# A change to a kernel

A Trainium2 kernel in Tile for eight cores. Each change is traced through the code before it is run; then its result is given, and at the end why.

## The inputs

From the reference program:

~~~python
kernel_name = 'mk_adj_ffn_d2_adj_r2_7f5fae'
~~~

The reference program's inputs, by name, type and shape, before any split over the cores:

~~~text
x: bfloat16 [4096, 128]
adj: bfloat16 [4096, 4096]
L0_gnn_W: bfloat16 [128, 128]
L0_gnn_B: bfloat16 [128]
L0_ffn_W_ih: bfloat16 [512, 128]
L0_ffn_W_hh: bfloat16 [512, 128]
L0_ffn_b_ih: bfloat16 [512]
L0_ffn_b_hh: bfloat16 [512]
L0_ffn_W_lin: bfloat16 [2, 128]
L0_ffn_b_lin: bfloat16 [2]
L0_ffn_fw_att: bfloat16 [1, 128]
L0_ffn_bw_att: bfloat16 [1, 128]
L1_gnn_neigh_W: bfloat16 [128, 128]
L1_gnn_lin_W: bfloat16 [128, 256]
L1_ffn_ln1_w: bfloat16 [128]
L1_ffn_ln2_w: bfloat16 [128]
L1_ffn_wq: bfloat16 [128, 128]
L1_ffn_wk: bfloat16 [64, 128]
L1_ffn_wv: bfloat16 [64, 128]
L1_ffn_wo: bfloat16 [128, 128]
L1_ffn_router_w: bfloat16 [8, 128]
L1_ffn_w1: bfloat16 [8, 341, 128]
L1_ffn_w2: bfloat16 [8, 128, 341]
L1_ffn_w3: bfloat16 [8, 341, 128]
~~~

## The kernel

This version passes the check below. Parts that the changes do not touch are left out, as marked.

~~~python
import numpy as np
import ml_dtypes
from concourse import mybir
import concourse.bass as bass
F32 = mybir.dt.float32
BF = mybir.dt.bfloat16
F16 = mybir.dt.float16
I32 = mybir.dt.int32
AF = mybir.ActivationFunctionType
OP = mybir.AluOpType
AX = mybir.AxisListType
T = 4096
L = 64
K = 8
W0 = 576
NW = W0 + 512
PADV = W0 // 8
TOL = 2.0 ** -7
NE, HID = 8, 341
DBG = None
def input_shard_spec():
    return {}
def _rope_consts():
    inv = 1.0 / 10000.0 ** (np.arange(0, 32, 2, dtype=np.float32) / 32)
    fr = np.outer(np.arange(T, dtype=np.float32), inv)
    emb = np.concatenate([fr, fr], axis=-1).astype(np.float32)
    out = np.zeros((8, 2, 128, 512), np.float32)
    for r in range(8):
        for b in (0, 64):
            out[r, 0, b:b + 32] = np.cos(emb[r::8]).T
            out[r, 1, b:b + 32] = np.sin(emb[r::8]).T
    return out
def _mask_const():
    a = np.arange(128)
    m = np.zeros((8, 128, 8, 128), np.float32)
    for r in range(8):
        for k in range(8):
            ok = (a[None, :] < a[:, None]) | ((a[None, :] == a[:, None]) & (k <= r))
            m[r, :, k, :] = np.where(ok, 0.0, -1e30)
    return m.astype(ml_dtypes.bfloat16)
def _rows_const():
    m = np.zeros((1, W0 + T), np.float32)
    m[:, :W0] = 1.0
    return m.astype(ml_dtypes.bfloat16)
def kernel(tc, ins, outs):
    nc = tc.nc
    out = outs[0]
    V, A, G, PE = nc.vector, nc.scalar, nc.gpsimd, nc.tensor
    GROUPS = [list(range(8))]
    pid = nc.partition_id()
    rope_d = nc.inline_tensor(_rope_consts(), "rope_tab")
    mask_d = nc.inline_tensor(_mask_const(), "mask_tab")
    rows_d = nc.inline_tensor(_rows_const(), "rows_tab")
    def allgather(dst, src):
        with tc.collective(replica_groups=GROUPS, shared_outs=[dst], sems=1) as cc:
            (recv,) = cc.sems
            cc.remote_dma_broadcast_einops(dst, src, remote_sem=recv, repeat="R p f -> S p R f")
            cc.wait_inc(recv, 16, acquire=[dst])
    def own(ap):
        return ap.rearrange("(q p r) f -> r p q f", p=128, r=8)[bass.ds(pid, 1)].rearrange("o p q f -> (o p) q f")
    def dump(t):
        with tc.sbuf_pool(name="dbg", bufs=1) as dp:
            ob = dp.tile([128, 4, 128], BF, name="dbgo")
            V.tensor_copy(ob[:], t)
            nc.sync.dma_start(out=out.rearrange("(q p r) f -> r p q f", p=128, r=8)[0], in_=ob[:])
    with tc.sbuf_pool(name="const", bufs=1) as cp:
        ident = cp.tile([128, 128], BF, name="ident")
        V.memset(ident[:], 0.0)
        G.affine_select(out=ident[:], in_=ident[:], pattern=[[-1, 128]], compare_op=OP.not_equal, fill=1.0, base=0, channel_multiplier=1)
        idf = cp.tile([128, 128], F32, name="idf")
        V.tensor_copy(idf[:], ident[:])
        id16 = cp.tile([128, 128], F16, name="id16")
        V.tensor_copy(id16[:], ident[:])
        neg2 = cp.tile([128, 1], F32, name="neg2")
        V.memset(neg2[:], -2.0)
        eps5 = cp.tile([128, 1], F32, name="eps5")
        V.memset(eps5[:], 1e-5)
        eps6 = cp.tile([128, 1], F32, name="eps6")
        V.memset(eps6[:], 1e-6)
        ones = cp.tile([128, 1], BF, name="ones")
        V.memset(ones[:], 1.0)
        onesf = cp.tile([128, 1], F32, name="onesf")
        V.memset(onesf[:], 1.0)
        aT = cp.tile([128, 32, 512], BF, name="aT")
        x1 = cp.tile([128, 4, 128], F32, name="x1")
        zT = cp.tile([128, 512], F16, name="zT")
        def tables(name):
            tc.keep_in_program_order(A.preload_act_table_set(name))
        def rsq(dst, src, eps):
            A.activation(dst, src, AF.Ln, bias=eps[:])
            A.activation(dst, dst, AF.Exp, scale=-0.5)
        def stats(wk, src):
            st = wk.tile([128, 4, 6], F32, name="st")
            mv = wk.tile([128, 4, 2], F32, name="mv")
            rs = wk.tile([128, 4, 1], F32, name="rs")
            for q in range(4):
                V.bn_stats(st[:, q, :], src[:, q, :])
                V.bn_aggr(mv[:, q, :], st[:, q, :])
            rsq(rs[:], mv[:, :, 1:2], eps5)
            return mv, rs
        def norm(dst, src, mv, rs):
            for q in range(4):
                V.tensor_scalar(dst[:, q, :], src[:, q, :], mv[:, q, 0:1], rs[:, q, :], OP.subtract, OP.mult)
        GO = (1, 0, 2, 3)
        whT = cp.tile([128, 4, 128], F16, name="whT")
        wiT = cp.tile([128, 4, 128], F16, name="wiT")
        bcol = cp.tile([128, 4], F32, name="bcol")
        kneg = cp.tile([1, 128], F16, name="kneg")
        V.memset(kneg[:], -30000.0)
        krow = cp.tile([1, W0], F16, name="krow")
        with tc.sbuf_pool(name="g0", bufs=1) as gp, tc.sbuf_pool(name="g0w", bufs=3) as wk, \
                tc.psum_pool(name="g0t", bufs=2) as pt, tc.psum_pool(name="g0a", bufs=1) as pa:
            tables("natural_log_exp_and_others")
            xo = gp.tile([128, 4, 128], BF, name="xo")
# ... lines 115 to 117 left out
            for qq in range(4):
                t = gp.tile([128, 4, 1024], BF, name=f"adj{qq}")
                nc.sync.dma_start(out=t[:], in_=av[bass.ds(pid, 1), :, :, qq * 1024:(qq + 1) * 1024].rearrange("o p q c -> (o p) q c"))
                adv.append(t[:].rearrange("p q (m r) -> p q r m", r=8))
            Wg = gp.tile([128, 128], BF, name="Wg")
            nc.scalar.dma_start(out=Wg[:], in_=ins["L0_gnn_W"][:, :])
            Bb = gp.tile([128, 128], BF, name="Bb")
            nc.scalar.dma_start(out=Bb[:], in_=ins["L0_gnn_B"].rearrange("(o f) -> o f", o=1).to_broadcast([128, 128]))
            wih = gp.tile([128, 4, 128], BF, name="wih")
            nc.scalar.dma_start(out=wih[:], in_=ins["L0_ffn_W_ih"].rearrange("(g p) f -> p g f", p=128))
            whh = gp.tile([128, 4, 128], BF, name="whh")
            nc.scalar.dma_start(out=whh[:], in_=ins["L0_ffn_W_hh"].rearrange("(g p) f -> p g f", p=128))
            bb = gp.tile([128, 2, 4], BF, name="bb")
            nc.scalar.dma_start(out=bb[:, 0, :], in_=ins["L0_ffn_b_ih"].rearrange("(g p) -> p g", p=128))
            nc.scalar.dma_start(out=bb[:, 1, :], in_=ins["L0_ffn_b_hh"].rearrange("(g p) -> p g", p=128))
            krb = gp.tile([1, W0], BF, name="krb")
            nc.scalar.dma_start(out=krb[:], in_=rows_d[:, bass.ds(pid * 512, W0)])
            xn = gp.tile([128, 4, 129], F16, name="xn")
# ... lines 136 to 138 left out
            xna = gp.tile([128, 8, 516], F16, name="xna")
            with tc.collective(replica_groups=GROUPS, shared_outs=[xna[:]], sems=1) as cc:
                (recv,) = cc.sems
                cc.remote_dma_broadcast_einops(xna[:], xn[:].rearrange("p q f -> p (q f)"), remote_sem=recv, repeat="R p f -> S p R f")
                for a, g in enumerate(GO):
                    for src, dst in ((wih, wiT), (whh, whT)):
                        tp = pt.tile([128, 128], BF, name="tp")
# ... lines 146 to 150 left out
            wT = gp.tile([128, 32, 512], F16, name="wT")
            acc = [pa.tile([128, 129], F32, name=f"acc{q}") for q in range(4)]
            def gather(g):
                for u in range(2):
                    jt = 2 * g + u
                    for q in range(4):
                        PE.matmul(acc[q][:], wT[:, jt, q * 128:(q + 1) * 128], xna[:, jt % 8, (jt // 8) * 129:(jt // 8 + 1) * 129], start=(jt == 0), stop=(jt == 31))
            for g in range(16):
                ps = pt.tile([128, 2, 512], BF, name="tps")
# ... lines 160 to 166 left out
                m = wk.tile([128, 2, 512], BF, name="m")
                V.tensor_scalar(m[:], at, 1e-15, None, OP.max)
                y = wk.tile([128, 2, 512], F32, name="y")
                A.activation(y[:], m[:], AF.Ln)
                A.activation(y[:], y[:], AF.Exp, scale=-1.0)
                y2 = wk.tile([128, 2, 512], F32, name="y2")
                V.scalar_tensor_tensor(y2[:], y[:], 2.0, y[:], OP.subtract, OP.mult)
                ee = wk.tile([128, 2, 512], F16, name="ee")
                A.activation(ee[:], y2[:], AF.Exp, scale=-2.0, bias=neg2[:])
                mk = wk.tile([128, 2, 512], F16, name="mk")
# ... lines 177 to 182 left out
            for q in range(4):
                gs = wk.tile([128, 128], F16, name="gs")
                V.tensor_copy(gs[:], acc[q][:, 0:128])
                tp = pt.tile([128, 128], F16, name="tp")
                PE.transpose(tp[:], gs[:], id16[:])
                gT = wk.tile([128, 128], F16, name="gT")
                V.tensor_copy(gT[:], tp[:])
                t1 = wk.tile([128, 128], F32, name="t1")
                V.scalar_tensor_tensor(t1[:], Bb[:], acc[q][:, 128:129], xo[:, q, :], OP.mult, OP.add)
                mm = pa.tile([128, 128], F32, name=f"acc{q}")
                PE.matmul(mm[:], gT[:], Wg[:], start=True, stop=True)
                V.tensor_tensor(x1[:, q, :], mm[:], t1[:], OP.add)
            z = wk.tile([128, 4, 128], F16, name="z")
            mv, rs = stats(wk, x1)
            norm(z, x1, mv, rs)
            for q in range(4):
                tp = pt.tile([128, 128], F16, name="tp")
                PE.transpose(tp[:], z[:, q, :], id16[:])
                A.copy(zT[:, q * 128:(q + 1) * 128], tp[:])
        if DBG == "x1":
            dump(x1[:])
            return
        wlin = cp.tile([128, 2, 128], F16, name="wlin")
        fwbw = cp.tile([128, 2], F32, name="fwbw")
        thr = cp.tile([128, 1], F32, name="thr")
        nfw = cp.tile([128, 1], F32, name="nfw")
        cfb = cp.tile([128, 1], F32, name="cfb")
        linAT = cp.tile([128, 128], F16, name="linAT")
        wfold = cp.tile([128, 128], F16, name="wfold")
        ln1 = cp.tile([128, 1], F32, name="ln1")
        ln2 = cp.tile([128, 1], F32, name="ln2")
        wqT = cp.tile([128, 2, 2, 128], F16, name="wqT")
        wkT = cp.tile([128, 2, 128], F16, name="wkT")
        wvT = cp.tile([128, 64], F16, name="wvT")
        woT = cp.tile([128, 128], F16, name="woT")
        rwT = cp.tile([128, 8], F32, name="rwT")
        w1T = cp.tile([128, 8, 341], BF, name="w1T")
        w3T = cp.tile([128, 8, 341], BF, name="w3T")
        w2T = cp.tile([128, 8, 3, 128], BF, name="w2T")
        rdeg = cp.tile([128, 4], F32, name="rdeg")
        dgp = cp.tile([128, 4, 4], F32, name="dgp")
        cs = cp.tile([128, 2, 512], F32, name="cs")
        mkt = cp.tile([128, 8, 128], BF, name="mkt")
        id2 = cp.tile([128, 2, 128], BF, name="id2")
        def background(wl, pt, arrived):
            def later(**kw):
                tc.add_manual_dep(nc.sync.dma_start(**kw).ins, arrived.ins.name, mybir.DependencyInfo(mybir.DependencyClass.Sync, mybir.DependencyReason.DATA))
            def load(name, shape, src):
                t = wl.tile(shape, BF, name=name)
                later(out=t[:], in_=src)
                return t
# ... lines 234 to 247 left out
            for nm in ("L1_ffn_w1", "L1_ffn_w3"):
                t = wl.tile([128, 8, 3, 128], BF, name=nm)
                for s in range(3):
                    n = 128 if s < 2 else 85
                    later(out=t[0:n, :, s, :], in_=ins[nm][:, s * 128:s * 128 + n, :].rearrange("e p c -> p e c"))
                w13.append(t)
            w2 = load("w2", [128, 8, 341], ins["L1_ffn_w2"].rearrange("e c h -> c e h"))
            later(out=cs[:], in_=rope_d[bass.ds(pid, 1)].rearrange("o s p f -> p (o s) f"))
            later(out=mkt[:], in_=mask_d[bass.ds(pid, 1)].rearrange("o p r k -> p (o r) k"))
            linBT = wl.tile([128, 128], BF, name="linBT")
            wqt = wl.tile([128, 4, 32], F16, name="wqt")
            wkt = wl.tile([128, 2, 32], F16, name="wkt")
            wlf = wl.tile([128, 2], F32, name="wlf")
            on = wl.tile([128, 128], F32, name="on")
            def tr(dst, src, scale=None):
                n, m = src.shape
                tp = pt.tile([128, 2, 128], BF, name="btp")
                PE.transpose(tp[0:m, 0, 0:n], src, ident[0:n, 0:n])
                if scale is None:
                    return lambda: A.copy(dst, tp[0:m, 0, 0:n])
                return lambda: A.activation(dst, tp[0:m, 0, 0:n], AF.Copy, scale=scale)
# ... lines 269 to 285 left out
            def fold():
                tp = pt.tile([128, 128], F32, name="btp")
                PE.matmul(tp[:], neigh[:], linBT[:], start=True, stop=True)
                return lambda: A.copy(wfold[:], tp[:])
            def rot():
                for s in range(2):
                    b = 64 * s
                    for h in (0, 1):
                        G.tensor_copy(wqT[:, 0, h, b:b + 32], wqt[:, 2 * s + h, :])
                        G.tensor_scalar(wqT[:, 1, h, b:b + 16], wqt[:, 2 * s + h, 16:32], -1.0, None, OP.mult)
                        G.tensor_copy(wqT[:, 1, h, b + 16:b + 32], wqt[:, 2 * s + h, 0:16])
                    G.tensor_copy(wkT[:, 0, b:b + 32], wkt[:, s, :])
                    G.tensor_scalar(wkT[:, 1, b:b + 16], wkt[:, s, 16:32], -1.0, None, OP.mult)
                    G.tensor_copy(wkT[:, 1, b + 16:b + 32], wkt[:, s, 0:16])
            def up(t, dst, e, c):
                tp = pt.tile([128, 2, 128], BF, name="btp")
                for s in ((0, 1), (2,))[c]:
                    n = 128 if s < 2 else 85
                    PE.transpose(tp[:, s % 2, 0:n], t[0:n, e, s, :], ident[0:n, 0:n])
                if c:
                    return lambda: A.copy(dst[:, e, 256:341], tp[:, 0, 0:85])
                return lambda: A.copy(dst[:, e, 0:256], tp[:].rearrange("p s n -> p (s n)"))
            def down(e, c):
                tp = pt.tile([128, 2, 128], BF, name="btp")
                for s in ((0, 1), (2,))[c]:
                    n = 128 if s < 2 else 85
                    PE.transpose(tp[0:n, s % 2, :], w2[:, e, s * 128:s * 128 + n], ident[:])
                if c:
                    return lambda: A.copy(w2T[0:85, e, 2, :], tp[0:85, 0, :])
                return lambda: A.copy(w2T[:, e, 0:2, :], tp[:])
            def degree(q, c):
                dg = pt.tile([128, 1], F32, name="btp")
                for jt in range(8 * c, 8 * c + 8):
                    PE.matmul(dg[:], aT[:, jt, q * 128:(q + 1) * 128], ones[:], start=(jt == 8 * c), stop=(jt == 8 * c + 7))
                return lambda: A.copy(dgp[:, q, c:c + 1], dg[:])
            jobs = [small, lambda: tr(linAT[:], lin[:, 0:128]), lambda: tr(linBT[:], lin[:, 128:256]), fold,
                    lambda: tr(wqt[:].rearrange("c h d -> c (h d)"), wq[:], ln1[:]),
                    lambda: tr(wkt[:].rearrange("c h d -> c (h d)"), wk_[:], ln1[:]),
                    lambda: tr(wvT[:], wv[:], ln1[:]), lambda: tr(woT[:], wo[:]), lambda: tr(rwT[:], rw[:]), rot]
            for e in range(8):
                for c in range(2):
                    jobs += [lambda e=e, c=c: up(w13[0], w1T, e, c), lambda e=e, c=c: up(w13[1], w3T, e, c), lambda e=e, c=c: down(e, c)]
            jobs += [lambda q=q, c=c: degree(q, c) for q in range(4) for c in range(4)]
            return jobs
        x2 = cp.tile([128, 4, 128], F32, name="x2")
        with tc.sbuf_pool(name="ls", bufs=1) as lp, tc.sbuf_pool(name="lw", bufs=3) as wk:
            zall = lp.tile([128, 8, PADV + 512], F16, name="zall")
            G.memset(zall[:, :, 0:PADV], 0.0)
            allgather(zall[:, :, PADV:], zT[:])
            zw = lp.tile([128, PADV + 64, 8], F16, name="zw")
            arrived = V.tensor_copy(zw[:], zall[:, :, bass.ds(pid * 64, PADV + 64)].rearrange("p r v -> p v r"))
            zwf = zw[:].rearrange("p v r -> p (v r)")
            xp = lp.tile([128, 4, NW + L], F16, name="xp")
            def project(px, dst, src, g, n, early, i):
                ps = px.tile([128, 512], F32, name="xps")
                shut = g == 1 and early < W0
                PE.matmul(ps[:, 0:n], wiT[:, g, :], src, start=True, stop=True)
                if shut:
                    m = min(n, W0 - early)
                    PE.matmul(ps[:, 0:m], kneg[:], krow[:, early:early + m], start=False, stop=True, skip_group_check=True)
                if i % 2:
                    A.activation(dst, ps[:, 0:n], AF.Identity, bias=bcol[:, g:g + 1])
                else:
                    V.tensor_scalar(dst, ps[:, 0:n], bcol[:, g:g + 1], None, OP.add)
            with tc.psum_pool(name="lx", bufs=6) as px:
                for g in range(4):
                    for i, c in enumerate(range(0, NW, 512)):
                        n = min(512, NW - c)
                        project(px, xp[:, g, c:c + n], zwf[:, c:c + n], g, n, c, i + g)
            pk = lp.tile([128, 546], F16, name="pk")
            Hall = lp.tile([128, 512], F16, name="Hall")
            Hown = Hall[:].rearrange("p (k l) -> p k l", l=L)
            def local(pool, h, dst, hi, lo):
                ps = pool.tile([128, 512], F32, name="lds")
                for i in range(2):
                    PE.matmul(ps[:], wlin[:, i, :], h, start=(i == 0), stop=(i == 1))
                w = wk.tile([128, 512], F32, name="lw")
                V.scalar_tensor_tensor(w[:], ps[:], thr[:], h, OP.is_gt, OP.mult)
                inc = wk.tile([128, 512], F32, name="inc")
                V.tensor_tensor_scan(inc[:], w[:], w[:], 0.0, OP.add, OP.bypass)
                A.activation(w[:], w[:], AF.Copy, scale=nfw[:])
                V.tensor_copy(hi, inc[:, 511:512])
                V.tensor_tensor(lo, inc[:, 511:512], hi, OP.subtract)
                t = wk.tile([128, 512], F32, name="lt")
                V.scalar_tensor_tensor(t[:], h, 2.0, w[:], OP.mult, OP.add)
                V.scalar_tensor_tensor(dst, inc[:], cfb[:], t[:], OP.mult, OP.add)
            def steps(n, kk, Dd, c, h, xpv, hdst, note, ps2, pth, jobs=()):
                gs = 512 // (2 * kk)
                def preload(t):
                    b = (ps2.tile([128, gs, 1, kk], F32, name="pbf"), ps2.tile([128, gs, 2, kk], F32, name="pbi"), ps2.tile([128, gs, 1, kk], F32, name="pbo"))
                    m = min(gs, n - t)
                    for p, g0, g1 in ((b[0], 0, 1), (b[1], 1, 3), (b[2], 3, 4)):
                        PE.matmul(p[:, 0:m], id16[:], xpv(t, m)[:, :, g0:g1, :], start=True, stop=False, skip_group_check=True)
                    return b
                nxt = preload(0)
                for t in range(n):
                    s = t % gs
                    if s == 0:
                        cur, nxt = nxt, None
                    for p, k, g in ((cur[0], 0, 0), (cur[1], 0, 1), (cur[1], 1, 2), (cur[2], 0, 3)):
                        PE.matmul(p[:, s, k, :], whT[:, g, :], h, start=False, stop=True, skip_group_check=True)
                    if s == gs // 2 and t + gs - s < n:
                        nxt = preload(t + gs - s)
                    job = None
                    if t >= 40 and t % 4 == 2 and (t - 40) // 4 < len(jobs):
                        job = jobs[(t - 40) // 4]()
                    D0, D1 = Dd[t % 2]
                    F = wk.tile([128, kk], F32, name=f"F{kk}")
                    O = wk.tile([128, kk], F32, name=f"O{kk}")
                    A.activation(F[:], cur[0][:, s, 0, :], AF.Sigmoid)
                    A.activation(D0[:, :, 1], cur[1][:, s, 0, :], AF.Sigmoid)
                    A.activation(D1[:, :, 0], cur[1][:, s, 1, :], AF.Tanh)
                    A.activation(O[:], cur[2][:, s, 0, :], AF.Sigmoid)
                    V.tensor_tensor(D1[:, :, 1], F[:], c, OP.mult)
                    V.tensor_copy(wk.tile([128, 1], F32, name="scr")[:], D1[:, 0:1, 0])
                    C = wk.tile([128, kk, 2], F32, name=f"C{kk}")
                    V.tensor_tensor_scan(C[:].rearrange("p a b -> p (a b)"), D0[:].rearrange("p a b -> p (a b)"), D1[:].rearrange("p a b -> p (a b)"), 0.0, OP.mult, OP.add)
                    c = C[:, :, 1]
                    th = pth.tile([128, kk], F32, name="th")
                    A.activation(th[:], c, AF.Tanh)
                    if job is not None:
                        job()
                    h = hdst(t)
                    V.tensor_tensor(h, O[:], th[:], OP.mult)
                    note(t, c, h)
            def mkD(pool, kk):
                r = []
                for i in range(2):
                    D0 = pool.tile([128, kk, 2], F32, name=f"D0{i}{kk}")
                    D1 = pool.tile([128, kk, 2], F32, name=f"D1{i}{kk}")
                    V.memset(D0[:], 0.0)
                    V.memset(D1[:], 0.0)
                    r.append((D0, D1))
                return r
            c0 = lp.tile([128, K], F32, name="c0")
            V.memset(c0[:], 0.0)
            h0 = lp.tile([128, K], F16, name="h0")
            V.memset(h0[:], 0.0)
            def hdst(t):
                if t < W0:
                    return wk.tile([128, K], F16, name="hb")[:]
                return Hown[:, :, t - W0]
            def note(t, c, h):
                if t == W0 - 1:
                    G.tensor_copy(pk[:, 512:520], h)
                    G.tensor_copy(pk[:, 520:528], c)
                if t == W0 + L - 1:
                    G.tensor_copy(pk[:, 528:536], h)
                    V.tensor_copy(pk[:, 536:544], c)
            def win(v, t, gs, l, k):
                return v[:, :, t:t + l * k].rearrange("p g (k l) -> p l g k", l=l)[:, 0:gs, :, :]
# ... lines 437 to 442 left out
            pall = lp.tile([128, 8, 546], F16, name="pall")
            allgather(pall[:], pk[:])
            SH = lp.tile([128, 64], F16, name="SH")
            SS = lp.tile([128, 64], F32, name="SS")
            EH = lp.tile([128, 65], F16, name="EH")
            ES = lp.tile([128, 65], F32, name="ES")
            V.tensor_copy(SH[:], pall[:, :, 512:520])
            V.tensor_copy(SS[:], pall[:, :, 520:528])
            V.memset(EH[:, 0:1], 0.0)
            V.memset(ES[:, 0:1], 0.0)
            V.tensor_copy(EH[:, 1:65], pall[:, :, 528:536])
            V.tensor_copy(ES[:, 1:65], pall[:, :, 536:544])
            V.tensor_reduce(rdeg[:], dgp[:], AX.X, OP.add)
            V.tensor_scalar(rdeg[:], rdeg[:], 1.0, None, OP.add)
            V.reciprocal(rdeg[:], rdeg[:])
            flag = lp.tile([1, 1], I32, name="flag")
            def check(ps):
                d = wk.tile([128, 2, 64], F32, name="d")
                V.tensor_tensor(d[:, 0, :], EH[:, 0:64], SH[:], OP.subtract)
                V.tensor_tensor(d[:, 1, :], ES[:, 0:64], SS[:], OP.subtract)
                V.tensor_tensor(d[:], d[:], d[:], OP.mult)
                ds = wk.tile([128, 2], F32, name="ds")
                V.tensor_reduce(ds[:], d[:], AX.X, OP.add)
                PE.matmul(ps, onesf[:], ds[:], start=True, stop=True)
                e2 = wk.tile([1, 2], F32, name="e2")
                V.tensor_copy(e2[:], ps)
                V.tensor_scalar(e2[:, 1:2], e2[:, 1:2], 0.25, None, OP.mult)
                mx = wk.tile([1, 1], F32, name="mx")
                V.tensor_reduce(mx[:], e2[:], AX.X, OP.max)
                V.tensor_scalar(flag[:], mx[:], TOL * TOL * 63 * 128, None, OP.is_gt)
                return nc.values_load(flag[0:1, 0:1], min_val=0, max_val=1)
            if DBG == "mm":
                d = lp.tile([128, 4, 128], F32, name="dd")
# ... lines 476 to 482 left out
            with tc.psum_pool(name="pf", bufs=1) as pf:
                bad = check(pf.tile([1, 2], F32, name="pfs")[:])
            with tc.If(bad > 0):
                with tc.sbuf_pool(name="fb", bufs=1) as fp:
                    xpa = fp.tile([128, 4, T], F16, name="xpa")
                    zf = fp.tile([128, 512, 8], F16, name="zf")
                    V.tensor_copy(zf[:], zall[:, :, PADV:].rearrange("p r v -> p v r"))
                    zff = zf[:].rearrange("p v r -> p (v r)")
                    with tc.psum_pool(name="fx", bufs=2) as px:
                        for g in range(4):
                            for c in range(0, T, 512):
                                project(px, xpa[:, g, c:c + 512], zff[:, c:c + 512], g, 512, W0, c // 512)
                    D64 = mkD(fp, 64)
                    Hf = fp.tile([128, 8, 8, L], F16, name="Hf")
                    with tc.psum_pool(name="f2", bufs=2) as ps2, tc.psum_pool(name="ft", bufs=2) as pth, tc.For_i(0, 63):
                        go = nc.values_load(flag[0:1, 0:1], min_val=0, max_val=1)
                        with tc.If(go > 0):
                            V.tensor_copy(SH[:], EH[:, 0:64])
                            V.tensor_copy(SS[:], ES[:, 0:64])
                            def nt(t, c, h):
                                if t == L - 1:
                                    V.tensor_copy(ES[:, 1:65], c)
                                    V.tensor_copy(EH[:, 1:65].rearrange("p (r k) -> p r k", k=8), h)
                            steps(L, 64, D64, SS[:], SH[:], lambda t, gs: xpa[:].rearrange("p g (k l) -> p l g k", l=L)[:, t:t + gs, :, :], lambda t: Hf[:, :, :, t], nt, ps2, pth)
                            check(pth.tile([128, 64], F32, name="th")[0:1, 0:2])
                    with tc.psum_pool(name="fl", bufs=2) as px:
                        for r in range(8):
                            local(px, Hf[:, r].rearrange("p k l -> p (k l)"), pall[:, r, 0:512], pall[:, r, 544:545], pall[:, r, 545:546])
            with tc.psum_pool(name="plt", bufs=2) as pt:
                tot = lp.tile([128, 8], F32, name="tot")
                cum = lp.tile([128, 8], F32, name="cum")
                off = lp.tile([128, 8], F32, name="off")
                tb = lp.tile([128, 1], F32, name="tb")
                V.tensor_tensor(tot[:], pall[:, :, 544], pall[:, :, 545], OP.add)
                V.tensor_tensor_scan(cum[:], tot[:], tot[:], 0.0, OP.add, OP.bypass)
                V.tensor_tensor(tb[:], cum[:, 7:8], fwbw[:, 1:2], OP.mult)
                V.tensor_tensor(off[:], cum[:], tot[:], OP.subtract)
                V.tensor_scalar(off[:], off[:], cfb[:], tb[:], OP.mult, OP.add)
                o1 = lp.tile([128, 512], F32, name="o1")
                av = pall[:, :, 0:512].rearrange("p r (v s) -> p s r v", s=8)[:, bass.ds(pid, 1)].rearrange("p o r v -> p (o r) v")
                for r in range(8):
                    A.activation(o1[:, r * 64:(r + 1) * 64], av[:, r, :], AF.Identity, bias=off[:, r:r + 1])
                tables("natural_log_exp_and_others")
                for q in range(4):
                    tp = pt.tile([128, 128], F32, name="tpf")
                    PE.transpose(tp[:], o1[:, q * 128:(q + 1) * 128], idf[:])
                    V.tensor_tensor(x2[:, q, :], x1[:, q, :], tp[:], OP.add)
        if DBG == "x2":
            dump(x2[:])
            return
        def warm(pool, n):
            for i in range(n):
                ps = pool.tile([128, 512], F32, name="warm")
                PE.matmul(ps[:], aT[:, 0, 0:128], aT[:, 0, :], start=True, stop=True)
        x3 = cp.tile([128, 4, 128], F32, name="x3")
        with tc.sbuf_pool(name="g1", bufs=1) as gp, tc.sbuf_pool(name="g1w", bufs=2) as wk, \
                tc.psum_pool(name="g1t", bufs=2) as pt, tc.psum_pool(name="g1a", bufs=1) as pa:
            xn2 = gp.tile([128, 4, 128], F16, name="xn2")
            mv, rs = stats(wk, x2)
            norm(xn2, x2, mv, rs)
            xna = gp.tile([128, 8, 512], F16, name="xna")
            allgather(xna[:], xn2[:].rearrange("p q f -> p (q f)"))
            xb = gp.tile([128, 4, 128], F32, name="xb")
            for q in range(4):
                tp = pt.tile([128, 128], F16, name="tp")
                PE.transpose(tp[:], xn2[:, q, :], id16[:])
                xT = wk.tile([128, 128], F16, name="xT")
                V.tensor_copy(xT[:], tp[:])
                ps = pt.tile([128, 128], F32, name="pm")
                PE.matmul(ps[:], xT[:], linAT[:], start=True, stop=True)
                V.tensor_tensor(xb[:, q, :], x2[:, q, :], ps[:], OP.add)
            ga = pa.tile([128, 512], F32, name="ga")
            for jt in range(32):
                PE.matmul(ga[:], xna[:, jt % 8, (jt // 8) * 128:(jt // 8 + 1) * 128], aT[:, jt, :], start=(jt == 0), stop=(jt == 31))
            gT = gp.tile([128, 512], F16, name="gT")
            V.tensor_copy(gT[:], ga[:])
            for q in range(4):
                ps = pt.tile([128, 128], F32, name="pm")
                PE.matmul(ps[:], gT[:, q * 128:(q + 1) * 128], wfold[:], start=True, stop=True)
                V.scalar_tensor_tensor(x3[:, q, :], ps[:], rdeg[:, q:q + 1], xb[:, q, :], OP.mult, OP.add)
        if DBG == "x3":
            dump(x3[:])
            return
        u = cp.tile([128, 4, 128], F32, name="u")
        with tc.sbuf_pool(name="at", bufs=1) as ap, tc.sbuf_pool(name="atw", bufs=3) as wk:
            kv = ap.tile([128, 776], F16, name="kv")
            kva = ap.tile([128, 8, 776], F16, name="kva")
            qa = ap.tile([128, 4, 512], F16, name="qa")
            G.memset(qa[:], 0.0)
            yT = ap.tile([128, 512], F16, name="yT")
            hT = ap.tile([128, 512], F16, name="hT")
            with tc.psum_pool(name="aq", bufs=1) as pq, tc.psum_pool(name="aqt", bufs=2) as pt:
                mv, rs = stats(wk, x3)
                norm(u, x3, mv, rs)
                r1 = wk.tile([128, 4, 1], F32, name="r1")
                V.tensor_tensor(r1[:], rs[:], rs[:], OP.mult)
                V.tensor_tensor(r1[:], r1[:], mv[:, :, 1:2], OP.mult)
                rsq(r1[:], r1[:], eps6)
                hn = wk.tile([128, 4, 128], F16, name="hn")
                for q in range(4):
                    V.tensor_scalar(hn[:, q, :], u[:, q, :], r1[:, q, :], None, OP.mult)
                    tp = pt.tile([128, 128], F16, name="tp")
                    PE.transpose(tp[:], hn[:, q, :], id16[:])
                    V.tensor_copy(hT[:, q * 128:(q + 1) * 128], tp[:])
                vv = kv[:, 512:776].rearrange("p (q g d) -> p q g d", q=4, g=2)
                V.memset(vv[:, :, :, 32:33], 1.0)
                def rope(lhs, dsts):
                    p0 = pq.tile([128, 512], F32, name="p0")
                    p1 = pq.tile([128, 512], F32, name="p1")
                    PE.matmul(p0[:], lhs(0), hT[:], start=True, stop=True)
                    PE.matmul(p1[:], lhs(1), hT[:], start=True, stop=True)
                    a = wk.tile([128, 512], F32, name="ra")
                    b = wk.tile([128, 512], F32, name="rb")
                    V.tensor_tensor(a[:], p0[:], cs[:, 0, :], OP.mult)
                    V.tensor_tensor(b[:], p1[:], cs[:, 1, :], OP.mult)
                    for sl, dst in dsts:
                        V.tensor_tensor(dst, a[sl], b[sl], OP.add)
                rope(lambda ro: wkT[:, ro, :], [(slice(0, 128), kv[:, 0:512])])
                for q in range(4):
                    p2 = pt.tile([128, 64], F32, name="p2")
                    PE.matmul(p2[:], hT[:, q * 128:(q + 1) * 128], wvT[:], start=True, stop=True)
                    V.tensor_copy(vv[:, q, :, 0:32], p2[:].rearrange("p (g d) -> p g d", g=2))
                for b in (32, 96):
                    V.memset(kv[b:b + 1, 0:512], 1.0)
                with tc.collective(replica_groups=GROUPS, shared_outs=[kva[:]], sems=1) as cc:
                    (recv,) = cc.sems
                    cc.remote_dma_broadcast_einops(kva[:], kv[:], remote_sem=recv, repeat="R p f -> S p R f")
                    for s in range(2):
                        rope(lambda ro: wqT[:, ro, s, :], [(slice(b, b + 32), qa[b:b + 32, s + b // 32, :]) for b in (0, 64)])
                    cc.wait_inc(recv, 16, acquire=[kva[:]])
            flT = cp.tile([128, 512], F16, name="flT")
            we = cp.tile([128, 4, 8], F32, name="we")
            with tc.psum_pool(name="an", bufs=3) as pn, tc.psum_pool(name="as", bufs=2) as psx, tc.psum_pool(name="ao", bufs=1) as po:
                negm = [ap.tile([128, 2, 128], F32, name=f"negm{i}") for i in range(2)]
                V.memset(negm[0][:], 0.0)
                G.memset(negm[1][:], 0.0)
                ys = [ap.tile([128, 4, 32], F32, name=f"ys{j}") for j in range(4)]
                def natural(j, kvh):
                    b = 64 * kvh
                    n = 128 * (j + 1)
                    nr = 512 // n if j < 2 else 1
                    nb = 8 // nr
                    mx = wk.tile([128, 2, 8], F32, name="mx")
                    for s in range(2):
                        for i in range(nb):
                            r0 = i * nr
                            ps = pn.tile([128, 512], F32, name="pn")
                            PE.matmul(ps[:, 0:nr * n], qa[:, 2 * kvh + s, j * 128:(j + 1) * 128], kva[:, r0:r0 + nr, 0:n], start=True, stop=False)
                            PE.matmul(ps[:, 0:nr * n].rearrange("p (r n) -> p r n", n=n)[:, :, n - 128:n], ident[:], mkt[:, r0:r0 + nr, :], start=False, stop=True)
                            V.tensor_reduce(mx[:, s, i:i + 1], ps[:, 0:nr * n], AX.X, OP.max)
                            yield
                    ng = negm[kvh]
                    m1 = wk.tile([128, 2], F32, name="m1")
                    V.tensor_reduce(m1[:], mx[:, :, 0:nb], AX.X, OP.max)
                    V.tensor_scalar(ng[:, :, b + 32], m1[:], -1.0, None, OP.mult)
                    tp = pn.tile([128, 512], F32, name="pn")
                    for s in range(2):
                        PE.transpose(tp[:, s * 128:(s + 1) * 128], ng[:, s, :], idf[:])
                    V.tensor_copy(qa[b + 32:b + 33, 2 * kvh:2 * kvh + 2, j * 128:(j + 1) * 128], tp[b + 32:b + 33, 0:256].rearrange("p (s q) -> p s q", s=2))
                    yield
                def transposed(j, kvh):
                    acc = po.tile([128, 2, 33], F32, name="yacc")
                    tiles = [(jk, r) for jk in range(j + 1) for r in range(8)]
                    pend = None
                    for i in range(0, len(tiles) + 4, 4):
                        cur = None
                        if i < len(tiles):
                            ps = psx.tile([128, 4, 256], F32, name="sT")
                            for v in range(4):
                                jk, r = tiles[i + v]
                                o = ps[:, v, :]
                                PE.matmul(o, kva[:, r, jk * 128:(jk + 1) * 128], qa[:, 2 * kvh:2 * kvh + 2, j * 128:(j + 1) * 128], start=(v % 2 == 0), stop=False, skip_group_check=True)
                                if jk == j:
                                    PE.matmul(o, mkt[:, r, :], id2[:], start=False, stop=True, skip_group_check=True)
                            pT = wk.tile([128, 4, 2, 128], F16, name="pT")
                            A.activation(pT[:].rearrange("p a b c -> p (a b c)"), ps[:].rearrange("p a b -> p (a b)"), AF.Exp, scale=float(32.0 ** -0.5))
                            cur = (i, pT)
                        if pend is not None:
                            k, pT = pend
                            for v in range(4):
                                jk, r = tiles[k + v]
                                o = 512 + jk * 66 + kvh * 33
                                for s in range(2):
                                    PE.matmul(acc[:, s, :], pT[:, v, s, :], kva[:, r, o:o + 33], start=(k == 0 and v == 0 and s == 0), stop=(k + v == len(tiles) - 1), skip_group_check=True)
                        pend = cur
                        yield
                    def tail():
                        rd = wk.tile([128, 2, 1], F32, name="rd")
                        V.reciprocal(rd[:], acc[:, :, 32:33])
                        for s in range(2):
                            V.tensor_scalar(ys[j][:, 2 * kvh + s, :], acc[:, s, 0:32], rd[:, s, :], None, OP.mult)
                        if kvh == 1:
                            slow.append(finish(j))
                    tails.append(tail)
                def finish(q):
                    sl = slice(q * 128, (q + 1) * 128)
                    tp = pn.tile([128, 512], F32, name="pn")
# ... lines 680 to 682 left out
                    ps = pn.tile([128, 512], F32, name="pn")
# ... lines 684 to 686 left out
                    r2 = wk.tile([128, 1], F32, name="r2")
                    sq = wk.tile([128, 128], F32, name="sq")
# ... lines 689 to 692 left out
                    fn = wk.tile([128, 128], F32, name="fn")
# ... lines 694 to 696 left out
                    tp = pn.tile([128, 512], F32, name="pn")
                    PE.transpose(tp[:, 0:128], fn[:], idf[:])
                    flf = wk.tile([128, 128], F32, name="flf")
# ... lines 700 to 702 left out
                    lg = pn.tile([128, 512], F32, name="pn")
                    PE.matmul(lg[:, 0:8], flf[:], rwT[:], start=True, stop=True)
                    l0 = wk.tile([128, 8], F32, name="l0")
                    V.tensor_copy(l0[:], lg[:, 0:8])
                    yield
                    m8 = wk.tile([128, 8], F32, name="m8")
                    V.max(m8[:], l0[:])
                    nm = wk.tile([128, 1], F32, name="nm")
                    V.tensor_scalar(nm[:], m8[:, 0:1], -1.0, None, OP.mult)
                    p = wk.tile([128, 8], F32, name="p")
                    sm = wk.tile([128, 1], F32, name="sm")
# ... lines 714 to 718 left out
                    s2 = wk.tile([128, 1], F32, name="s2")
# ... lines 720 to 723 left out
                    rp = wk.tile([128, 8], F32, name="rp")
# ... lines 725 to 729 left out
                def trickle():
                    while slow:
                        if next(slow[0], 0) == 0:
                            slow.pop(0)
                        else:
                            return
# ... lines 736 to 770 left out
        with tc.sbuf_pool(name="mo", bufs=1) as mp, tc.sbuf_pool(name="mow", bufs=3) as wk:
            tables("silu_and_others")
            with tc.psum_pool(name="mh", bufs=3) as ph, tc.psum_pool(name="my", bufs=2) as py:
                def up(e):
                    hh = wk.tile([128, 3, 512], BF, name="hh")
                    for s in range(3):
                        n = 128 if s < 2 else 85
                        h1 = ph.tile([128, 512], F32, name="h1")
                        h3 = ph.tile([128, 512], F32, name="h3")
                        PE.matmul(h1[0:n, :], w1T[:, e, s * 128:s * 128 + n], flT[:], start=True, stop=True)
                        PE.matmul(h3[0:n, :], w3T[:, e, s * 128:s * 128 + n], flT[:], start=True, stop=True)
                        sl = wk.tile([128, 512], F32, name="sl")
                        A.activation(sl[0:n, :], h1[0:n, :], AF.Silu)
                        V.tensor_tensor(hh[0:n, s, :], sl[0:n, :], h3[0:n, :], OP.mult)
                    return hh
                def down(e, hh):
                    yp = py.tile([128, 4, 128], F32, name="yp")
                    for q in range(4):
                        for s in range(3):
                            n = 128 if s < 2 else 85
                            PE.matmul(yp[:, q, :], hh[0:n, s, q * 128:(q + 1) * 128], w2T[0:n, e, s, :], start=(q == 0 and s == 0), stop=(s == 2), skip_group_check=True)
                    for q in (0, 1):
                        V.scalar_tensor_tensor(x3[:, q, :], yp[:, q, :], we[:, q, e:e + 1], x3[:, q, :], OP.mult, OP.add)
                    ya = wk.tile([128, 2, 128], F32, name="ya")
                    for q in (2, 3):
                        A.activation(ya[:, q - 2, :], yp[:, q, :], AF.Copy, scale=we[:, q, e:e + 1])
                    G.tensor_tensor(x3[:, 2:4, :], x3[:, 2:4, :], ya[:], OP.add)
# ... lines 798 to 802 left out
            fo = mp.tile([128, 512], BF, name="fo")
            V.tensor_copy(fo[:], x3[:].rearrange("p q f -> p (q f)"))
            fa = mp.tile([128, 8, 512], BF, name="fa")
            allgather(fa[:], fo[:])
            ft = mp.tile([128, 4, 8, 128], BF, name="ft")
# ... lines 808 to 811 left out
~~~

## The check

Each version is built for the chip and then run in the instruction-level simulator with its race detector on. The run must end, and the outputs must be finite and agree with the reference within bounds. A version can fail by a data race, a semaphore race, a deadlock, NaN or inf, wrong values, a read of memory that it has not written, or a refusal by the build. The simulator fills memory that was never written with NaN and refuses most reads of bytes that still belong to an earlier tile. Tile gives a tile its slot at its first write; tiles of one tag take their slots in the order in which the code first writes them, while other ready work may be reordered; a deadlock over slots is found when the kernel is built.

## Change 1, to the kernel above

~~~diff
--- before.py
+++ after.py
@@ -75,6 +75,8 @@
         V.memset(neg2[:], -2.0)
         eps5 = cp.tile([128, 1], F32, name="eps5")
         V.memset(eps5[:], 1e-5)
+        eps11 = cp.tile([128, 1], F32, name="eps11")
+        V.memset(eps11[:], 1e-11)
         eps6 = cp.tile([128, 1], F32, name="eps6")
         V.memset(eps6[:], 1e-6)
         ones = cp.tile([128, 1], BF, name="ones")
@@ -224,6 +226,8 @@
         cs = cp.tile([128, 2, 512], F32, name="cs")
         mkt = cp.tile([128, 8, 128], BF, name="mkt")
         id2 = cp.tile([128, 2, 128], BF, name="id2")
+        one3 = cp.tile([128, 1], F32, name="one3")
+        V.tensor_tensor(one3[:], ident[:, 32:33], ident[:, 96:97], OP.add)
         def background(wl, pt, arrived):
             def later(**kw):
                 tc.add_manual_dep(nc.sync.dma_start(**kw).ins, arrived.ins.name, mybir.DependencyInfo(mybir.DependencyClass.Sync, mybir.DependencyReason.DATA))
@@ -328,6 +332,7 @@
             jobs += [lambda q=q, c=c: degree(q, c) for q in range(4) for c in range(4)]
             return jobs
         x2 = cp.tile([128, 4, 128], F32, name="x2")
+        xn2 = cp.tile([128, 4, 128], F16, name="xn2")
         with tc.sbuf_pool(name="ls", bufs=1) as lp, tc.sbuf_pool(name="lw", bufs=3) as wk:
             zall = lp.tile([128, 8, PADV + 512], F16, name="zall")
             G.memset(zall[:, :, 0:PADV], 0.0)
@@ -480,8 +485,30 @@
                 V.memset(d[:, :, 64:128], 0.0)
                 dump(d[:])
                 return
-            with tc.psum_pool(name="pf", bufs=1) as pf:
+            def expand(pt):
+                tot = wk.tile([128, 8], F32, name="tot")
+                cum = wk.tile([128, 8], F32, name="cum")
+                off = wk.tile([128, 8], F32, name="off")
+                tb = wk.tile([128, 1], F32, name="tb")
+                V.tensor_tensor(tot[:], pall[:, :, 544], pall[:, :, 545], OP.add)
+                V.tensor_tensor_scan(cum[:], tot[:], tot[:], 0.0, OP.add, OP.bypass)
+                V.tensor_tensor(tb[:], cum[:, 7:8], fwbw[:, 1:2], OP.mult)
+                V.tensor_tensor(off[:], cum[:], tot[:], OP.subtract)
+                V.tensor_scalar(off[:], off[:], cfb[:], tb[:], OP.mult, OP.add)
+                o1 = wk.tile([128, 512], F32, name="o1")
+                av = pall[:, :, 0:512].rearrange("p r (v s) -> p s r v", s=8)[:, bass.ds(pid, 1)].rearrange("p o r v -> p (o r) v")
+                for r in range(8):
+                    A.activation(o1[:, r * 64:(r + 1) * 64], av[:, r, :], AF.Identity, bias=off[:, r:r + 1])
+                tables("natural_log_exp_and_others")
+                for q in range(4):
+                    tp = pt.tile([128, 128], F32, name="tpf")
+                    PE.transpose(tp[:], o1[:, q * 128:(q + 1) * 128], idf[:])
+                    V.tensor_tensor(x2[:, q, :], x1[:, q, :], tp[:], OP.add)
+                mv, rs = stats(wk, x2)
+                norm(xn2, x2, mv, rs)
+            with tc.psum_pool(name="pf", bufs=2) as pf:
                 bad = check(pf.tile([1, 2], F32, name="pfs")[:])
+                expand(pf)
             with tc.If(bad > 0):
                 with tc.sbuf_pool(name="fb", bufs=1) as fp:
                     xpa = fp.tile([128, 4, T], F16, name="xpa")
@@ -505,44 +532,25 @@
                                     V.tensor_copy(EH[:, 1:65].rearrange("p (r k) -> p r k", k=8), h)
                             steps(L, 64, D64, SS[:], SH[:], lambda t, gs: xpa[:].rearrange("p g (k l) -> p l g k", l=L)[:, t:t + gs, :, :], lambda t: Hf[:, :, :, t], nt, ps2, pth)
                             check(pth.tile([128, 64], F32, name="th")[0:1, 0:2])
-                    with tc.psum_pool(name="fl", bufs=2) as px:
+                    with tc.psum_pool(name="fl", bufs=2) as px, tc.psum_pool(name="fe", bufs=2) as pe:
                         for r in range(8):
                             local(px, Hf[:, r].rearrange("p k l -> p (k l)"), pall[:, r, 0:512], pall[:, r, 544:545], pall[:, r, 545:546])
-            with tc.psum_pool(name="plt", bufs=2) as pt:
-                tot = lp.tile([128, 8], F32, name="tot")
-                cum = lp.tile([128, 8], F32, name="cum")
-                off = lp.tile([128, 8], F32, name="off")
-                tb = lp.tile([128, 1], F32, name="tb")
-                V.tensor_tensor(tot[:], pall[:, :, 544], pall[:, :, 545], OP.add)
-                V.tensor_tensor_scan(cum[:], tot[:], tot[:], 0.0, OP.add, OP.bypass)
-                V.tensor_tensor(tb[:], cum[:, 7:8], fwbw[:, 1:2], OP.mult)
-                V.tensor_tensor(off[:], cum[:], tot[:], OP.subtract)
-                V.tensor_scalar(off[:], off[:], cfb[:], tb[:], OP.mult, OP.add)
-                o1 = lp.tile([128, 512], F32, name="o1")
-                av = pall[:, :, 0:512].rearrange("p r (v s) -> p s r v", s=8)[:, bass.ds(pid, 1)].rearrange("p o r v -> p (o r) v")
-                for r in range(8):
-                    A.activation(o1[:, r * 64:(r + 1) * 64], av[:, r, :], AF.Identity, bias=off[:, r:r + 1])
-                tables("natural_log_exp_and_others")
-                for q in range(4):
-                    tp = pt.tile([128, 128], F32, name="tpf")
-                    PE.transpose(tp[:], o1[:, q * 128:(q + 1) * 128], idf[:])
-                    V.tensor_tensor(x2[:, q, :], x1[:, q, :], tp[:], OP.add)
+                        expand(pe)
         if DBG == "x2":
             dump(x2[:])
             return
         def warm(pool, n):
+            ps = pool.tile([128, 512], F32, name="warm")
             for i in range(n):
-                ps = pool.tile([128, 512], F32, name="warm")
                 PE.matmul(ps[:], aT[:, 0, 0:128], aT[:, 0, :], start=True, stop=True)
         x3 = cp.tile([128, 4, 128], F32, name="x3")
         with tc.sbuf_pool(name="g1", bufs=1) as gp, tc.sbuf_pool(name="g1w", bufs=2) as wk, \
                 tc.psum_pool(name="g1t", bufs=2) as pt, tc.psum_pool(name="g1a", bufs=1) as pa:
-            xn2 = gp.tile([128, 4, 128], F16, name="xn2")
-            mv, rs = stats(wk, x2)
-            norm(xn2, x2, mv, rs)
+            tables("natural_log_exp_and_others")
             xna = gp.tile([128, 8, 512], F16, name="xna")
             allgather(xna[:], xn2[:].rearrange("p q f -> p (q f)"))
             xb = gp.tile([128, 4, 128], F32, name="xb")
+            warm(pa, 10)
             for q in range(4):
                 tp = pt.tile([128, 128], F16, name="tp")
                 PE.transpose(tp[:], xn2[:, q, :], id16[:])
@@ -573,19 +581,17 @@
             hT = ap.tile([128, 512], F16, name="hT")
             with tc.psum_pool(name="aq", bufs=1) as pq, tc.psum_pool(name="aqt", bufs=2) as pt:
                 mv, rs = stats(wk, x3)
-                norm(u, x3, mv, rs)
                 r1 = wk.tile([128, 4, 1], F32, name="r1")
-                V.tensor_tensor(r1[:], rs[:], rs[:], OP.mult)
-                V.tensor_tensor(r1[:], r1[:], mv[:, :, 1:2], OP.mult)
-                rsq(r1[:], r1[:], eps6)
+                A.activation(r1[:], mv[:, :, 1:2], AF.Ln, scale=1.0 + 1e-6, bias=eps11[:])
+                A.activation(r1[:], r1[:], AF.Exp, scale=-0.5)
                 hn = wk.tile([128, 4, 128], F16, name="hn")
                 for q in range(4):
-                    V.tensor_scalar(hn[:, q, :], u[:, q, :], r1[:, q, :], None, OP.mult)
+                    V.tensor_scalar(hn[:, q, :], x3[:, q, :], mv[:, q, 0:1], r1[:, q, :], OP.subtract, OP.mult)
                     tp = pt.tile([128, 128], F16, name="tp")
                     PE.transpose(tp[:], hn[:, q, :], id16[:])
                     V.tensor_copy(hT[:, q * 128:(q + 1) * 128], tp[:])
                 vv = kv[:, 512:776].rearrange("p (q g d) -> p q g d", q=4, g=2)
-                V.memset(vv[:, :, :, 32:33], 1.0)
+                G.memset(vv[:, :, :, 32:33], 1.0)
                 def rope(lhs, dsts):
                     p0 = pq.tile([128, 512], F32, name="p0")
                     p1 = pq.tile([128, 512], F32, name="p1")
@@ -596,19 +602,23 @@
                     V.tensor_tensor(a[:], p0[:], cs[:, 0, :], OP.mult)
                     V.tensor_tensor(b[:], p1[:], cs[:, 1, :], OP.mult)
                     for sl, dst in dsts:
-                        V.tensor_tensor(dst, a[sl], b[sl], OP.add)
-                rope(lambda ro: wkT[:, ro, :], [(slice(0, 128), kv[:, 0:512])])
+                        if dst is None:
+                            V.scalar_tensor_tensor(kv[:, 0:512], a[:], one3[:], b[:], OP.add, OP.add)
+                        else:
+                            V.tensor_tensor(dst, a[sl], b[sl], OP.add)
+                rope(lambda ro: wkT[:, ro, :], [(None, None)])
                 for q in range(4):
                     p2 = pt.tile([128, 64], F32, name="p2")
                     PE.matmul(p2[:], hT[:, q * 128:(q + 1) * 128], wvT[:], start=True, stop=True)
-                    V.tensor_copy(vv[:, q, :, 0:32], p2[:].rearrange("p (g d) -> p g d", g=2))
-                for b in (32, 96):
-                    V.memset(kv[b:b + 1, 0:512], 1.0)
+                    A.copy(vv[:, q, :, 0:32], p2[:].rearrange("p (g d) -> p g d", g=2))
                 with tc.collective(replica_groups=GROUPS, shared_outs=[kva[:]], sems=1) as cc:
                     (recv,) = cc.sems
                     cc.remote_dma_broadcast_einops(kva[:], kv[:], remote_sem=recv, repeat="R p f -> S p R f")
                     for s in range(2):
                         rope(lambda ro: wqT[:, ro, s, :], [(slice(b, b + 32), qa[b:b + 32, s + b // 32, :]) for b in (0, 64)])
+                    for q in range(4):
+                        G.tensor_scalar(u[:, q, :], x3[:, q, :], mv[:, q, 0:1], rs[:, q, :], OP.subtract, OP.mult)
+                    warm(pq, 6)
                     cc.wait_inc(recv, 16, acquire=[kva[:]])
             flT = cp.tile([128, 512], F16, name="flT")
             we = cp.tile([128, 4, 8], F32, name="we")
@@ -619,17 +629,22 @@
                 ys = [ap.tile([128, 4, 32], F32, name=f"ys{j}") for j in range(4)]
                 def natural(j, kvh):
                     b = 64 * kvh
-                    n = 128 * (j + 1)
-                    nr = 512 // n if j < 2 else 1
-                    nb = 8 // nr
+                    blocks = [(r, 4, 128 * j, 128 * j + 128) for r in (0, 4)]
+                    if j >= 2:
+                        blocks += [(r, 2, 0, 256) for r in (0, 2, 4, 6)]
+                    if j % 2:
+                        blocks += [(r, 4, 128 * j - 128, 128 * j) for r in (0, 4)]
+                    nb = len(blocks)
                     mx = wk.tile([128, 2, 8], F32, name="mx")
                     for s in range(2):
-                        for i in range(nb):
-                            r0 = i * nr
+                        for i, (r0, nr, c0, c1) in enumerate(blocks):
                             ps = pn.tile([128, 512], F32, name="pn")
-                            PE.matmul(ps[:, 0:nr * n], qa[:, 2 * kvh + s, j * 128:(j + 1) * 128], kva[:, r0:r0 + nr, 0:n], start=True, stop=False)
-                            PE.matmul(ps[:, 0:nr * n].rearrange("p (r n) -> p r n", n=n)[:, :, n - 128:n], ident[:], mkt[:, r0:r0 + nr, :], start=False, stop=True)
-                            V.tensor_reduce(mx[:, s, i:i + 1], ps[:, 0:nr * n], AX.X, OP.max)
+                            PE.matmul(ps[:], qa[:, 2 * kvh + s, j * 128:(j + 1) * 128], kva[:, r0:r0 + nr, c0:c1], start=True, stop=True)
+                            if i < 2:
+                                jk = wk.tile([128, 512], BF, name="junk")
+                                V.tensor_tensor_reduce(jk[:], ps[:], mkt[:, r0:r0 + 4, :].rearrange("p r k -> p (r k)"), 1.0, -3e38, OP.add, OP.max, accum_out=mx[:, s, i:i + 1])
+                            else:
+                                V.tensor_reduce(mx[:, s, i:i + 1], ps[:], AX.X, OP.max)
                             yield
                     ng = negm[kvh]
                     m1 = wk.tile([128, 2], F32, name="m1")
~~~

### Trace

1. Hunks in order.
 - `eps11`: new [128,1] F32 constant in `cp`.
 - `one3`: new [128,1] F32, the sum of `ident` columns 32 and 96.
 - `xn2`: moves from `gp` to `cp`, [128,4,128] F16, 1 KiB.
 - `expand(pt)`: the old `plt` block moved into a function, plus `stats` and `norm` into `xn2`; temporaries go from `lp` to `wk` (`lw`, bufs=3). It is called in `pf` (now bufs=2), before the If, and again in the If body with a new pool `fe`.
 - `warm`: one tile for n matmuls. `g1` uses the moved `xn2`, gains `tables(...)` and `warm(pa, 10)`.
 - Attention: `r1` from one Ln and one Exp, `hn` from `x3`, the `vv` memset on GpSimd, `vv` copies on ScalarE, the K rope with `one3` instead of two row memsets, `u` on GpSimd, `warm(pq, 6)`.
 - `natural`: new block list, mask added in `V.tensor_tensor_reduce` with a `junk` tile.

2. `one3`. `ident[p,32]` is 1 only at p=32 and `ident[p,96]` only at p=96, so `one3` is 1 at partitions 32 and 96 and 0 elsewhere. Both inputs start at partition 0, so the quadrant hazard does not arise. `ident` is complete after `affine_select`, at the top. Closed.

3. `expand` before the If. It reads `pall` after `allgather(pall[:], pk[:])`, `fwbw` and `cfb` from the background jobs, `x1` from g0. Every temporary is written before it is read: `tot`, `cum`, `tb`, `off`, eight `o1` slices of 64 covering 512, four `tpf`, then x2 quarters 0..3, then `stats`. The name `wk` inside resolves at call time to the `lw` pool, since `g1w` and `atw` rebind it later. PSUM: tags `pfs` and `tpf`, two slots each, 4 banks; `lx` is closed. Closed.

4. Does the taken branch see the new state? `local` rewrites `pall[:, r, 0:512]` and columns 544 and 545 after the first `expand` read them; that is a WAR that Tile tracks. `expand(pe)` then rewrites all of `x2` and `xn2`, so the later `allgather(xna[:], xn2...)` gets the corrected values. Banks: `fl` 2 plus `fe` 2; `f2` and `ft` are already closed. Tags such as `o1` are used twice with three slots, so no slot wait can form. In the untaken branch the first result stands, computed from unchanged `pall`, as the old block would have computed it.

5. Are the ACT tables right? The first `expand` leaves the ln/exp set active, while the If body runs Sigmoid and Tanh. The Trainium skill's ScalarE page says that the back end puts a load before every activation that needs one, so the preload is only placement. `g1` reloads after the If, before the next Ln. Closed.

6. Space. `o1` grows from 2 KiB once to 3 × 2 KiB, `xn2` adds 1 KiB, the rest is tens of bytes. The fallback's `xpa` 32 KiB, `zf` 8 KiB, `Hf` 8 KiB and D64 2 KiB, with `aT` 32 KiB, the weights of about 17 KiB, and the `ls` tiles of about 32 KiB, come to roughly 180 KiB against the 208 KiB that the skill's SBUF page gives as usable. Under the limit.

7. `warm`. `g1`: `tp` and `pm` take 4 banks, `warm` and `ga` 2, total 6. `aq`: `p0`, `p1`, `warm` 3, `aqt` `tp` and `p2` 4, total 7 of 8. Ten matmuls with `start=True` write the same tile on TensorE, which the skill states complete in program order; nothing reads them. `aT` is whole after g0. Closed.

8. `r1` algebra. Old: rs = (v+1e-5)^-1/2, r1 = (rs²v + 1e-6)^-1/2, hn = (x−m)·rs·r1. The product rs·r1 is (v + 1e-6(v+1e-5))^-1/2 = ((1+1e-6)v + 1e-11)^-1/2. New: Ln with scale 1+1e-6 and bias `eps11`, then Exp at −0.5. Identical; `hn` subtracts `mv[:, q, 0:1]` from `x3`. No zero reaches Ln. Closed.

9. `u` on GpSimd. Operands `x3`, `mv`, `rs`, `u` are all SBUF F32, so the ban on PSUM does not apply. `rs` comes from `stats(wk, x3)`, one allocation of the tag in this pool, alive until the read. Readers of `u` come later in `finish`, partly left out, and are ordered by Tile through the same tile; later writes to `x3` wait on these reads. The wait on `recv` does not depend on `u` or on `warm`, so no cycle arises.

10. Who makes kv rows 32 and 96 equal to 1 now? `V.scalar_tensor_tensor(kv[:, 0:512], a[:], one3[:], b[:], OP.add, OP.add)` gives a + one3 + b. `_rope_consts` fills rows 0..31 and 64..95 only, so `cs` is 0 at rows 32 and 96 and a = b = 0 there, provided the projection is finite. Does unwritten `wkT` reach it? `rot` writes columns 0..31 and 64..95; any fill of the rest would be in lines left out. Rows 33..63 of `kv` are made from the same columns and multiply into every score with `qa` zeros, so a NaN there would have spoilt the earlier scores too; the new row 32 adds no different requirement than row 33 has. `vv`: GpSimd writes element 32 of each group, ScalarE elements 0..31; disjoint bytes, both before the broadcast of `kv`.

11. `natural` block coverage, r from 0 to 7 over columns 0..128(j+1). j=0: diagonal 0:128 in two r-blocks, nb=2. j=1: diagonal 128:256 plus 0:128, nb=4. j=2: diagonal 256:384 plus four of 0:256, nb=6. j=3: diagonal 384:512, four of 0:256, two of 256:384, nb=8. Each matmul is 4×128 or 2×256 = 512 columns, one bank; nb ≤ 8 fits `mx`. Only the first two, i < 2, are diagonal and take `mkt[:, r0:r0+4, :]`, r0 = 0 or 4; the full earlier tiles need no mask.

12. The fused reduce. One input is PSUM (`ps`), one SBUF (`mkt`, contiguous 512), so the rule of one PSUM tensor input holds. `accum_out` is F32 in SBUF, `junk` BF16. Could a wholly masked half give inf? The max is then near −1e30, above −3e38, finite in BF16. The other half holds the own key, since k ≤ r allows it at equal a. If the max were rounded, softmax is unchanged by the shift, since the same value enters every score through row b+32. The argument order (scale, initial, op0, op1) reads consistently with 1.0, −3e38, add, max; the Trainium skill does not say how this form is checked.

13. Yields for j=2 fall from 17 to 13; each `pn` tile is still read before its yield, so the three slots rotate the same way. `weave` is left out; nothing printed counts the yields.

14. Weighing. No printed line shows a race, a missing writer or a bank excess. The riskiest new access is the `tensor_tensor_reduce` read of `ps` with `mkt`, closed by the single PSUM operand and F32 `accum_out`; next is the `one3` row, closed by the zero rows of `cs`. The forecast is a pass, with builder refusal of the new reduce form as the remaining doubt.

Verdict before the run: it passes the check (chance of passing: 82 in 100).

### Result

The version passed the check.

## Why change 1 passed

A near version read memory that it had not written, or went out of bounds:

~~~text
concourse.bass_interp.WorkerFailure: Worker process crashed during simulation: 1 (exit code 1), 2 (exit code 1), 3 (exit code 1), 4 (exit code 1), 5 (exit code 1), 6 (exit code 1), 7 (exit code 1), 8 (exit code 1)
Worker 1 raised RuntimeError: Attempt to read data for sbuf tensor u_15379 (id: 3657) accessed memory that's uninitialized
(The other workers' errors are in this exception's `raised`, and on stderr.)
~~~

From that version to this one:

~~~diff
--- before.py
+++ after.py
@@ -541,6 +541,6 @@
             return
         def warm(pool, n):
+            ps = pool.tile([128, 512], F32, name="warm")
             for i in range(n):
-                ps = pool.tile([128, 512], F32, name="warm")
                 PE.matmul(ps[:], aT[:, 0, 0:128], aT[:, 0, :], start=True, stop=True)
         x3 = cp.tile([128, 4, 128], F32, name="x3")
@@ -617,4 +617,7 @@
                     for s in range(2):
                         rope(lambda ro: wqT[:, ro, s, :], [(slice(b, b + 32), qa[b:b + 32, s + b // 32, :]) for b in (0, 64)])
+                    for q in range(4):
+                        G.tensor_scalar(u[:, q, :], x3[:, q, :], mv[:, q, 0:1], rs[:, q, :], OP.subtract, OP.mult)
+                    warm(pq, 6)
                     cc.wait_inc(recv, 16, acquire=[kva[:]])
             flT = cp.tile([128, 512], F16, name="flT")
~~~

The change deletes `norm(u, x3, mv, rs)`, which was the only printed write of `u`, and makes `hn` straight from `x3`. The tile `u = cp.tile([128, 4, 128], F32, name="u")` stays, and code after the K/V exchange still uses it. This is where the version could most easily have broken.

What keeps it right is the loop `G.tensor_scalar(u[:, q, :], x3[:, q, :], mv[:, q, 0:1], rs[:, q, :], OP.subtract, OP.mult)` for q in 0..3. It writes all four quarters with the values that `norm` gave. All of its operands are in SBUF, as GpSimd requires, and Tile orders it before later readers of the tile.

The near version lacks those two lines, and its run ends with "Attempt to read data for sbuf tensor u_15379 ... accessed memory that's uninitialized". The other differing lines do not touch `u`: `warm(pq, 6)` and the place of the `warm` tile only concern a PSUM tile that nothing reads. The rule comes from the check and the message: bytes that are read as those of `u` are here must be written before they are read, and a tile that is allocated but not written does not satisfy that. The reading line is likely in `finish`, which is partly left out.

On a chip. No chip run of this version is shown, and a pass in the simulator leaves that open.

The trace in hindsight. The forecast was right. Step 9 decided it: `u` is written for q 0..3 from live SBUF operands. It examined legality and order, but did not say that the removed `norm(u, ...)` had been the only printed writer. Step 13 is true: the old j=2 has `nr = 1`, `nb = 8`, so 2 × 8 + 1 = 17 yields; the new one has nb = 6, so 2 × 6 + 1 = 13; j=0, 1 and 3 keep 5, 9 and 17. Step 6 is false in two places, without effect on the result: "the rest is tens of bytes" leaves out `junk`, 1 KiB in each of three `atw` slots, and the tiles that it lists for the fallback add up to about 131 KiB, not 180. The pass settles the form of `tensor_tensor_reduce` and the finite rows behind `one3` for the simulator. Steps 9, 10 and 13 leaned on left-out lines.

To carry over. When a change removes the only printed write of a tile because one consumer no longer needs it, find every remaining reader of that tile and the new line that writes all its parts before them.
